# A change to a kernel

A Trainium2 kernel in raw Bass. Each change is traced through the code before it is run; then its result is given, and at the end why.

## The inputs

From the reference program:

~~~python
kernel_name = 'mk_lm_tower_d1_tok_ids1024_r4_835627'
~~~

The reference program's inputs, by name, type and shape:

~~~text
x: int32 [4, 512]
L0_tok_weight: float32 [256, 50257]
L0_tok_bias: float32 [256]
L0_attn_Wq: float32 [256, 128]
L0_attn_Wk: float32 [256, 128]
L0_attn_Wv: float32 [256, 256]
L0_attn_Wgk1: float32 [256, 16]
L0_attn_Wgk2: float32 [16, 128]
L0_attn_bgk2: float32 [128]
L0_attn_Wg: float32 [256, 256]
L0_attn_gnw: float32 [16]
L0_attn_Wo: float32 [256, 256]
L0_ffn_wq: float32 [256, 256]
L0_ffn_wk: float32 [256, 256]
L0_ffn_wv: float32 [256, 256]
L0_ffn_wo: float32 [256, 256]
L0_ffn_w_router: float32 [256, 8]
L0_ffn_wg: float32 [8, 256, 704]
L0_ffn_wu: float32 [8, 256, 704]
L0_ffn_wd: float32 [8, 704, 256]
L0_ffn_g1: float32 [256]
L0_ffn_g2: float32 [256]
~~~

## The kernel

This version passes the check below. Parts that the changes do not touch are left out, as marked.

~~~python
from contextlib import ExitStack
import numpy as np
import concourse.bass as bass
from concourse import mybir
ALU = mybir.AluOpType
ACT = mybir.ActivationFunctionType
AX = mybir.AxisListType
F32 = mybir.dt.float32
F16 = mybir.dt.float16
I32 = mybir.dt.int32
P = 128
B, T, D = 4, 512, 256
KC = D // P
TT = T // P
NT = B * TT
H = 16
DK, DV = 8, 16
# ... lines 18 to 21 left out
UH, U = 8, B * H // 8
VW = UH * (HD + 1) + 32 - (HD + 1)
ST = 64
X, HID, TOP = 8, 704, 2
HC = [(c * P, min(P, HID - c * P)) for c in range(-(-HID // P))]
XT = (NT * P * TOP + X * (P - 1)) // P
# ... lines 28 to 32 left out
def shape_constants():
# ... lines 34 to 42 left out
    rows = H * DK
    e_reset = np.ones((X, NT), np.float32)
    e_reset[:, 0] = 0
    f = lambda a: np.ascontiguousarray(a, np.float32)
    parts = [
# ... lines 48 to 53 left out
        ("rank8", f(np.broadcast_to(X - np.arange(X), (P, X)))),
        ("ereset", f(np.broadcast_to(e_reset.reshape(-1), (P, X * NT)))),
        ("xreset", f(np.broadcast_to(np.float32([0] + [1] * (X - 1)), (P, X)))),
# ... lines 57 to 62 left out
    first = [
        ("subreset", f(np.broadcast_to(gate, (P, T)))),
        ("headblock", f(np.arange(rows)[:, None] // DK == np.arange(H * DV)[None, :] // DV)),
        ("headmean", f((heads[:, None] == heads[None, :]) / DV)),
        ("headmask", f((np.arange(rows)[:, None] // DK) % HPG == np.arange(HPG)[None, :])),
    ]
    half = [
        ("ident16", np.eye(P)),
        ("future_k", np.where(i[None, :] > i[:, None], NEVER, 0)),
# ... lines 72 to 75 left out
    at, where = 0, {}
# ... lines 77 to 84 left out
        self.tensor, self.words, self.at = tensor, words, 0
# ... lines 86 to 113 left out
    def __init__(self, eng, sem, base=0):
        self.eng, self.sem, self.base, self.n = eng, sem, base, 0
# ... lines 116 to 119 left out
def linear_attention(nc, ctx, s):
# ... lines 121 to 135 left out
    ks = ar.take(TT, P)
# ... lines 137 to 148 left out
    ps, c = s.psum, s.const
# ... lines 150 to 154 left out
    sem = {n: ctx.enter_context(nc.semaphore("gla_" + n)) for n in names}
# ... lines 156 to 223 left out
    def _(eng):
# ... lines 225 to 232 left out
        def project(bank, w, n, name):
            for k in range(KC):
                m = eng.matmul(ps[0:n, bank, :], w[:, k, :], xT[:, k, :], start=k == 0, stop=k == KC - 1)
# ... lines 236 to 256 left out
        def chunks(b):
            eng.wait_ge(sem["v"], (b + 1) * TT)
            eng.wait_ge(sem["kst"], b + 1)
            for t in range(TT):
                m = eng.transpose(ps[:, 0, t * P:(t + 1) * P], ks[:, t, :], c("ident"))
# ... lines 262 to 266 left out
            def scores(t):
                for i, k in enumerate((ka, kb)):
# ... lines 269 to 278 left out
            for t in range(TT):
# ... lines 280 to 284 left out
                cols = slice(t * P, (t + 1) * P)
                for g in range(G):
                    eng.wait_ge(sem["att"], b * TT * G + t * G + g + 1)
                    for j in (0, 2, 1, 3):
                        pair = (g * HPG + j) // 2
                        rows = slice(32 * (pair % 4), 32 * (pair % 4) + 32)
                        m = eng.matmul(ps[rows, 4 + pair // 4, cols],
                                       vz[:, t, pair, 2 * (j % 2):2 * (j % 2) + 2, :].rearrange("p a d -> p (a d)"),
                                       att[:, g, j, :], start=j % 2 == 0, stop=True, skip_group_check=True)
                    m.then_inc(sem["used"], 1)
                if t:
                    eng.wait_ge(sem["sadd"], b * (TT - 1) + t)
                    for k in range(KC):
                        m = eng.matmul(ps[:, 4 + k, cols], state[:, t % 2, k * P:(k + 1) * P], qi[:, t, :],
                                       start=False, stop=True, skip_group_check=True)
# ... lines 300 to 327 left out
    def _(eng):
# ... lines 329 to 359 left out
        def queries_and_keys(b):
# ... lines 361 to 375 left out
            lo, hi = slice(0, SUB), slice(SUB, P)
# ... lines 377 to 381 left out
            o.after(eng.tensor_tensor(ks[:, :, hi], kp[:, :, hi], eo[:, :, hi], ALU.mult))
            eng.tensor_tensor(ks[:, :, lo], kb[:, :, lo], ei[:, :, P - 1:P].broadcast_to([P, TT, SUB]),
# ... lines 384 to 389 left out
            m.then_inc(sem["qx"], 1)
            o.after(eng.tensor_copy(qi[:, :, lo], qd[:, :, lo]))
            o.after(eng.tensor_tensor(qi[:, :, hi], qd[:, :, hi], ei[:, :, SUB - 1:SUB].broadcast_to([P, TT, SUB]),
                                      ALU.mult))
            o.after(eng.tensor_tensor(dec.unsqueeze(2), ei[:, :, SUB - 1:SUB], ei[:, :, P - 1:P], ALU.mult))
        def gate(b):
            for k in range(KC):
                eng.wait_ge(sem["th"], b * KC + k + 1)
                eng.scalar_tensor_tensor(sg[:, k, :], th, 1.0, ps[:, 6 + k, :], ALU.add, ALU.mult)\
                   .then_inc(sem["sg"], 1)
                eng.wait_ge(sem["sg"], b * KC + k + 1)
        def chunks(b):
            for t in range(TT):
                for g in range(G):
                    n = t * G + g
                    eng.wait_ge(sem["ap"], b * TT * G + n + 1)
                    if t:
                        eng.wait_ge(sem["used"], b * TT * G + n - G + 1)
                    eng.tensor_tensor(att[:, g, :, :], ps[:, g, :].rearrange("p (j n) -> p j n", j=HPG),
                                      spread(c("upto"), 1, HPG), ALU.mult).then_inc(sem["att"], 1)
                    if g == 1 and t < TT - 1:
                        eng.wait_ge(sem["sp"], b * (TT - 1) + t + 1)
                        own = dstate if t else state[:, 1, :]
                        m = eng.tensor_tensor(own, ps[:, 7, 0:D], c("headblock"), ALU.mult)
                        if t:
                            o.after(m)
                            m = eng.scalar_tensor_tensor(state[:, (t + 1) % 2, :], state[:, t % 2, :],
                                                         dec[:, t:t + 1], dstate, ALU.mult, ALU.add)
                        m.then_inc(sem["sadd"], 1)
                        eng.wait_ge(sem["sadd"], b * (TT - 1) + t + 1)
                if b + 1 < B and t == 1:
                    moments(b + 1)
                if b + 1 < B and t == 2:
                    layernorm(b + 1)
        def normalise(b):
            for k in range(KC):
                eng.wait_ge(sem["rinv"], b * KC + k + 1)
                o.after(eng.scalar_tensor_tensor(ogT[:, k, :], oT(k), s.gnw_half, ogT[:, k, :], ALU.mult, ALU.mult))
                eng.tensor_tensor(ogT[:, k, :], ogT[:, k, :], sg[:, k, :], ALU.mult).then_inc(sem["og"], 1)
        def add_outputs(b):
            for i in range(2):
                eng.wait_ge(sem["yp"], b * 2 + i + 1)
                hh = s.h[:, b * TT + 2 * i:b * TT + 2 * i + 2, :]
                eng.tensor_tensor(hh, hh, ps[:, 4 + i, :].rearrange("p (t d) -> p t d", t=2),
                                  ALU.add).then_inc(sem["h"], 1)
        moments(0)
        layernorm(0)
        gate_bias(0)
        for b in range(B):
            queries_and_keys(b)
            gate(b)
            if b:
                add_outputs(b - 1)
            chunks(b)
            if b + 1 < B:
                gate_bias(b + 1)
            normalise(b)
        add_outputs(B - 1)
def softmax_attention(nc, ctx, s):
    ar = Arena(s.scratch, s.scratch_words)
    x = ar.take(TT, D)
    heads = ar.take(TT, D)
    n1T = ar.take(KC, T)
    oT = ar.take(KC, T)
    nT = oT
    qk = ar.take(2, 2 * UH * HD)
    rot = ar.take(2 * UH * HD)
    sq = ar.take(TT, UH, ST, dtype=F16)
    sk = ar.take(TT, UH, ST, dtype=F16)
    qT = ar.take(2, UH // 2, T, dtype=F16)
    kT = ar.take(2, UH // 2, T, dtype=F16)
    va = ar.take(2, TT, VW)
    vh = va[:, :, :, 0:UH * (HD + 1)].rearrange("p u t (h d) -> p u t h d", h=UH)
    pT = ar.take(2, 10 * P)
    oq = ar.take(T)
    mx = ar.take(TT, UH)
    rden = ar.take(TT, 4)
    stats, mv, rn = ar.take(TT, 6), ar.take(B, TT, 2), ar.take(B, 2, TT)
    ssq, r2 = ar.take(TT), ar.take(TT)
    junk = ar.take(D)
# ... lines 470 to 476 stand in the diff
             "n2", "nTp", "nT", "lp", "lg", "split", "w0", "w1", "dve", "act", "pool"]
    sem = {n: ctx.enter_context(nc.semaphore("att_" + n)) for n in names}
    block = ctx.enter_context(nc.Block())
    has_next = lambda u: u + 1 < U
    new_sequence = lambda u: u >= 0 and u % 2 == 0 and u // 2 + 1 < B
    closing = lambda u: u >= 2 and u % 2 == 0
    routing_turn = lambda u: u >= 3 and u % 2
    @block.gpsimd
    def _(eng):
        o = Order(eng, sem["pool"])
        def split(n):
            eng.wait_ge(sem[f"w{n % 2}"], 16 * (n // 2 + 1))
            w, w16 = stage[:, n % 2, :], (s.wg, s.wu)[n % 2]
            o.after(eng.tensor_scalar(w, w, W_SCALE, None, ALU.mult))
            o.after(eng.tensor_copy(w16[:, n // 2, 0, :], w))
            eng.tensor_tensor(w16[:, n // 2, 1, :], w, w16[:, n // 2, 0, :], ALU.subtract).then_inc(sem["split"], 1)
        def norm_factors(b):
            eng.wait_ge(sem["mv"], b + 1)
            eng.tensor_scalar(rn[:, b, 0, :], mv[:, b, :, 1], 1e-5, None, ALU.add).then_inc(sem["pool"], 1)
            eng.tensor_scalar(rn[:, b, 1, :], mv[:, b, :, 1], 1.0 + 1e-6, 1e-11, ALU.mult, ALU.add)\
               .then_inc(sem["pool"], 1)
            o.n += 2
            eng.wait_ge(sem["pool"], o.n)
            r = rn[:, b].rearrange("p a t -> p (a t)")
            eng.tensor_tensor(r, r, c("powers")[:, 0:2 * TT], ALU.pow).then_inc(sem["rn"], 1)
        def rms_factors(b):
            eng.wait_ge(sem["ssq"], (b + 1) * TT)
            o.after(eng.tensor_scalar(r2, ssq, 1.0 / D, 1e-6, ALU.mult, ALU.add))
            eng.tensor_tensor(r2, r2, c("powers")[:, 0:TT], ALU.pow).then_inc(sem["r2"], 1)
        chunks = iter(range(2 * X * KC))
        def splits(n):
            for _ in range(n):
                split(next(chunks))
        norm_factors(0)
        for u in range(-1, U):
            splits(1 if u in (-1, U - 1) else 2)
            if new_sequence(u):
                norm_factors(u // 2 + 1)
            splits(1 if u in (-1, U - 1) else 2)
            if closing(u):
                rms_factors(u // 2 - 1)
        rms_factors(B - 1)
    @block.sync
    def _(eng):
        def store_tokens(b):
            eng.wait_ge(sem["n2"], (b + 1) * TT)
            eng.dma_start(s.tokens[b * TT * P:(b + 1) * TT * P, :].rearrange("(t p) d -> p t d", p=P),
                          s.n2[:, b * TT:(b + 1) * TT, :]).then_inc(s.tokens_out, 16)
        for n in range(2 * X * KC):
            if n >= 2:
                eng.wait_ge(sem["split"], n - 1)
            eng.dma_start(stage[:, n % 2, :], s.wgu_dram[n % 2][n // 2]).then_inc(sem[f"w{n % 2}"], 16)
            if n in (18, 26):
                store_tokens((n - 18) // 8)
        store_tokens(2)
        for b in range(3):
            eng.wait_ge(s.tokens_out, 16 * (b + 1))
            eng.wait_ge(sem["nTp"], (b + 1) * KC)
            for n in (2 * b, 2 * b + 1):
                s.load_down(eng, n)
        store_tokens(3)
    @block.scalar
    def _(eng):
        o = Order(eng, sem["act"])
        def n1_out(b, k):
            eng.wait_ge(sem["n1Tp"], b * KC + k + 1)
            eng.activation(n1T[:, k, :], ps[:, STK, :], ACT.Copy).then_inc(sem["n1T"], 1)
        def v_and_high(u, t):
            n = u * TT + t
            eng.wait_ge(sem["qkr"], n + 1)
            if u >= 2:
                eng.wait_ge(sem["pv"], (u - 1) * UH)
            hv = lambda a: a.rearrange("p (h d) -> p h d", d=HD)
            eng.activation(vh[:, u % 2, t, :, 0:HD], hv(ps[:, MAXB + t % 2, 2 * UH * HD:3 * UH * HD]), ACT.Copy)\
               .then_inc(sem["va"], 1)
            eng.wait_ge(sem["rope"], n + 1)
            if u:
                eng.wait_ge(sem["s2Tp"], u * 2)
            two = lambda a: a.rearrange("p h (j d) -> p h j d", d=HD)
            q, k = hv(qk[:, t % 2, 0:UH * HD]), hv(qk[:, t % 2, UH * HD:2 * UH * HD])
# ... lines 557 to 560 left out
        def stacks_out(u, t):
            eng.wait_ge(sem["sTp"], u * TT + t + 1)
            both = ps[:, STK, :].bitcast(F16).rearrange("p (s a n) -> p s a n", s=2, n=P)
            for i, dst in enumerate((qT, kT)):
                eng.activation(dst[:, u % 2, :, t * P:(t + 1) * P], both[:, i], ACT.Copy).then_inc(sem["stT"], 1)
        def shifted_q_out(u, ts):
            for t in ts:
                eng.wait_ge(sem["s2Tp"], u * 2 + t // 2 + 1)
                two = ps[:, (TAIL, STK)[t // 2], :].bitcast(F16).rearrange("p (s a n) -> p s a n", s=2, n=P)
                eng.activation(qT[:, u % 2, :, t * P:(t + 1) * P], two[:, t % 2], ACT.Copy).then_inc(sem["q2T"], 1)
        def exponentials(u, h):
            n = u * UH + h
# ... lines 573 to 584 left out
            if name == "oT" and b:
                eng.wait_ge(sem["lp"], b)
            if name == "nT":
                eng.wait_ge(sem["yp"], (b + 1) * 2)
            eng.activation(oT[:, k, :], ps[:, TAIL, :], ACT.Copy).then_inc(sem[name], 1)
        def squares(b):
            eng.wait_ge(sem["g"], (b + 1) * 2)
            for t in range(TT):
                eng.activation(junk, x[:, t, :], ACT.Square, accum_out=ssq[:, t:t + 1]).then_inc(sem["ssq"], 1)
                eng.wait_ge(sem["ssq"], b * TT + t + 1)
        def turn(u):
            def step(h):
                if u >= 0:
                    exponentials(u, h)
            step(0)
            if u >= 1:
                quad_out(2 * u - 1)
            step(1)
            if has_next(u):
                v_and_high(u + 1, 0)
                v_and_high(u + 1, 1)
            step(2)
            if has_next(u):
                stacks_out(u + 1, 0)
            if closing(u):
                tail_out("oT", u // 2 - 1, 0)
            step(3)
            if has_next(u):
                stacks_out(u + 1, 1)
            if closing(u):
                tail_out("oT", u // 2 - 1, 1)
            if routing_turn(u):
                tail_out("nT", (u - 3) // 2, 0)
            step(4)
            if u >= 0:
                quad_out(2 * u)
            if routing_turn(u):
                tail_out("nT", (u - 3) // 2, 1)
            if has_next(u):
                v_and_high(u + 1, 2)
                v_and_high(u + 1, 3)
            step(5)
            if has_next(u):
                stacks_out(u + 1, 2)
            step(6)
            if has_next(u):
                stacks_out(u + 1, 3)
            step(7)
            if new_sequence(u):
                n1_out(u // 2 + 1, 0)
            if closing(u):
                squares(u // 2 - 1)
            if new_sequence(u):
                n1_out(u // 2 + 1, 1)
            if has_next(u):
                shifted_q_out(u + 1, range(TT))
        for k in range(KC):
            n1_out(0, k)
        for u in range(-1, U):
            turn(u)
        quad_out(2 * U - 1)
        for k in range(KC):
            tail_out("oT", B - 1, k)
        squares(B - 1)
        for k in range(KC):
            tail_out("nT", B - 1, k)
    @block.tensor
    def _(eng):
        eng.wait_ge(s.att_w_in, s.att_w_n - 1)
        def n1_up(b, k):
            eng.wait_ge(sem["n1"], (b + 1) * TT)
            if k:
                eng.wait_ge(sem["n1T"], b * KC + k)
            elif b:
                eng.wait_ge(sem["stT"], 2 * (2 * b) * TT)
            for t in range(TT):
                m = eng.transpose(ps[:, STK, t * P:(t + 1) * P], s.n2[:, b * TT + t, k * P:(k + 1) * P], c("ident"))
            m.then_inc(sem["n1Tp"], 1)
        def project(u, t):
            n = u * TT + t
# ... lines 665 to 671 stand in the diff
            for k in range(KC):
                m = eng.matmul(ps[:, MAXB + t % 2, 0:3 * UH * HD], n1T[:, k, t * P:(t + 1) * P],
                               w[:, k, :, u % 2, :], start=k == 0, stop=k == KC - 1)
            m.then_inc(sem["pj"], 1)
        def stack_up(u, t):
            n = u * TT + t
            eng.wait_ge(sem["stk"], n + 1)
            if t:
                eng.wait_ge(sem["stT"], 2 * n)
            for i, stack in enumerate((sq, sk)):
                for a in range(UH // 2):
                    at_word = (i * UH // 2 + a) * P // 2
# ... lines 684 to 702 stand in the diff
                if t == 0:
                    eng.wait_ge(sem["stT"], 2 * (u + 1) * TT)
                    eng.wait_ge(sem["n1T"], min((u + 1) // 2 + 1, B) * KC)
                for a in range(UH // 2):
                    at_word = (t % 2 * UH // 2 + a) * P // 2
                    m = eng.transpose(ps[:, (TAIL, STK)[t // 2], at_word:at_word + P // 2].bitcast(F16),
                                      sq[:, t, 2 * a:2 * a + 2, :].rearrange("p h d -> p (h d)"), s.ident16)
                if t % 2:
                    m.then_inc(sem["s2Tp"], 1)
        def scores(u, h):
            n = u * UH + h
            rows = slice((h % 2) * ST, (h % 2 + 1) * ST)
            if n:
                eng.wait_ge(sem["exp"], n)
            spot = lambda kt, w: ps[:, at[kt] // 4, at[kt] % 4 * P:(at[kt] % 4 + w) * P]
            for kt in range(TT):
                eng.matmul(spot(kt, TT - kt), kT[rows, u % 2, h // 2, kt * P:(kt + 1) * P],
                           qT[rows, u % 2, h // 2, kt * P:T], start=kt != 3, stop=True, skip_group_check=True)
            for kt in range(TT):
                m = eng.matmul(spot(kt, 1), s.ident16, s.future_q, start=False, stop=True, skip_group_check=True)
            m.then_inc(sem["pp"], 1)
        def weighted_values(u, h):
            n, j = u * UH + h, h % 4
            eng.wait_ge(sem["exp"], n + 1)
            if j == 0 and n:
                eng.wait_ge(sem["oq"], n // 4)
            for kt in range(TT):
                m = eng.matmul(ps[32 * j:32 * j + 32, OUT, kt * P:T],
                               va[:, u % 2, kt, h * (HD + 1):h * (HD + 1) + 32],
                               pT[:, n % 2, at[kt] * P:(at[kt] + TT - kt) * P],
                               start=kt == 0, stop=True, skip_group_check=True)
            m.then_inc(sem["pv"], 1)
        def queries_back(quad):
            eng.wait_ge(sem["oq"], quad + 1)
            if quad:
                eng.wait_ge(sem["on"], quad)
            for t in range(TT):
                m = eng.transpose(ps[:, TAIL, t * P:(t + 1) * P], oq[:, t * P:(t + 1) * P], c("ident"))
            m.then_inc(sem["oqTp"], 1)
        def heads_up(b, k):
            eng.wait_ge(sem["on"], 4 * (b + 1))
            if k:
                eng.wait_ge(sem["oT"], b * KC + k)
            for t in range(TT):
                m = eng.transpose(ps[:, TAIL, t * P:(t + 1) * P], heads[:, t, k * P:(k + 1) * P], c("ident"))
            m.then_inc(sem["oTp"], 1)
        def output_projection(b, i):
            eng.wait_ge(sem["oT"], (b + 1) * KC)
            for t in (2 * i, 2 * i + 1):
                for k in range(KC):
                    m = eng.matmul(ps[:, TAIL, (t % 2) * D:(t % 2 + 1) * D], oT[:, k, t * P:(t + 1) * P],
                                   s.wo[:, k, :], start=k == 0, stop=k == KC - 1)
            m.then_inc(sem["yp"], 1)
        def n2_up(b, k):
            eng.wait_ge(sem["n2"], (b + 1) * TT)
            if k:
                eng.wait_ge(sem["nT"], b * KC + k)
            for t in range(TT):
                m = eng.transpose(ps[:, TAIL, t * P:(t + 1) * P], s.n2[:, b * TT + t, k * P:(k + 1) * P], c("ident"))
            m.then_inc(sem["nTp"], 1)
        def router(b):
            eng.wait_ge(sem["nT"], (b + 1) * KC)
            for t in range(TT):
                for k in range(KC):
                    m = eng.matmul(ps[:, TAIL, t * X:(t + 1) * X], nT[:, k, t * P:(t + 1) * P], s.wr[:, k, :],
                                   start=k == 0, stop=k == KC - 1)
            m.then_inc(sem["lp"], 1)
        def turn(u):
            last = (u - 3) // 2
            def step(h):
                if u >= 0:
                    if h < UH - 1:
                        scores(u, h + 1)
                    weighted_values(u, h)
            if has_next(u):
                project(u + 1, 0)
            if u >= 0:
                eng.wait_ge(sem["q2T"], (u + 1) * TT)
                scores(u, 0)
            if has_next(u):
                project(u + 1, 1)
            step(0)
            if u >= 1:
                queries_back(2 * u - 1)
            step(1)
            if closing(u):
                heads_up(u // 2 - 1, 0)
            if has_next(u):
                stack_up(u + 1, 0)
                project(u + 1, 2)
                project(u + 1, 3)
            step(2)
            if closing(u):
                heads_up(u // 2 - 1, 1)
            if routing_turn(u):
                eng.wait_ge(sem["on"], 2 * u)
                n2_up(last, 0)
            if has_next(u):
                stack_up(u + 1, 1)
            step(3)
            if closing(u):
                output_projection(u // 2 - 1, 0)
# ... lines 805 to 814 stand in the diff
                if routing_turn(u):
                    eng.wait_ge(sem["nT"], (last + 1) * KC)
# ... lines 817 to 826 stand in the diff
            if routing_turn(u):
                eng.wait_ge(sem["on"], 2 * u + 1)
# ... lines 829 to 843 stand in the diff
                if u >= 0:
                    eng.wait_ge(sem["on"], 2 * u + 1)
                if closing(u):
                    eng.wait_ge(sem["g"], (u // 2) * 2)
# ... lines 848 to 854 stand in the diff
        eng.wait_ge(s.att_w_in, s.att_w_n)
        for u in range(-1, U):
            turn(u)
        eng.wait_ge(sem["lg"], B - 1)
        queries_back(2 * U - 1)
        for k in range(KC):
            heads_up(B - 1, k)
        for i in range(2):
            if i:
                eng.wait_ge(sem["g"], (B - 1) * 2 + 1)
            output_projection(B - 1, i)
        eng.wait_ge(sem["g"], B * 2)
        for k in range(KC):
            n2_up(B - 1, k)
        router(B - 1)
    @block.vector
    def _(eng):
        eng.wait_ge(s.att_w_in, s.att_w_n - 1)
        o = Order(eng, sem["dve"])
        v3 = lambda a: a.rearrange("p (h d) -> p h d", d=HD)
        half = HD // 2
        def moments(b):
            for t in range(TT):
                eng.bn_stats(stats[:, t, :], s.h[:, b * TT + t, :]).then_inc(sem["dve"], 1)
            o.n += TT
            eng.wait_ge(sem["dve"], o.n)
            for t in range(TT):
                m = eng.bn_aggr(mv[:, b, t, :], stats[:, t, :])
                if t < TT - 1:
                    m.then_inc(sem["dve"], 1)
            o.n += TT - 1
            m.then_inc(sem["mv"], 1)
            eng.wait_ge(sem["mv"], b + 1)
            eng.wait_ge(sem["dve"], o.n)
        def normalised(b, factor, out, done):
            for t in range(TT):
                eng.tensor_scalar(out[:, t, :], s.h[:, b * TT + t, :], mv[:, b, t, 0:1], rn[:, b, factor, t:t + 1],
                                  ALU.subtract, ALU.mult).then_inc(sem[done], 1)
        def rmsnormed(b):
            eng.wait_ge(sem["rn"], b + 1)
            normalised(b, 1, s.n2[:, b * TT:(b + 1) * TT, :], "n1")
        def rotate(u, t):
            n = u * TT + t
            eng.wait_ge(sem["pj"], n + 1)
            if n >= 2:
                eng.wait_ge(sem["hi"], 2 * (n - 1))
            qkp = v3(ps[:, MAXB + t % 2, 0:2 * UH * HD])
            cos, sin = (c(name)[:, t * HD:(t + 1) * HD] for name in ("cos", "sin"))
            o.after(eng.tensor_tensor(v3(qk[:, t % 2]), qkp, spread(cos, 1, 2 * UH), ALU.mult))
            o.after(eng.tensor_tensor(v3(rot)[:, :, 0:half], qkp[:, :, half:HD], spread(sin[:, 0:half], 1, 2 * UH),
                                      ALU.mult))
            eng.tensor_tensor(v3(rot)[:, :, half:HD], qkp[:, :, 0:half], spread(sin[:, half:HD], 1, 2 * UH),
                              ALU.mult).then_inc(sem["qkr"], 1)
            eng.wait_ge(sem["qkr"], n + 1)
            eng.tensor_tensor(qk[:, t % 2], qk[:, t % 2], rot, ALU.add).then_inc(sem["rope"], 1)
            eng.wait_ge(sem["rope"], n + 1)
        def low_halves(u, t):
            n = u * TT + t
            eng.wait_ge(sem["hi"], 2 * n + 2)
            o.after(eng.memset(sq[:, t, :, 3 * HD:3 * HD + 1], 0.0))
            o.after(eng.scalar_tensor_tensor(sq[:, t, :, 2 * HD:3 * HD], v3(qk[:, t % 2, 0:UH * HD]), HD ** -0.5,
                                             sq[:, t, :, 0:HD], ALU.mult, ALU.subtract))
# ... lines 917 to 929 stand in the diff
                   .then_inc(sem["neg"], 1)
                eng.wait_ge(sem["neg"], u * TT + t + 1)
        def divided(quad):
            eng.wait_ge(sem["oqTp"], quad + 1)
            out = ps[:, TAIL, :].rearrange("p (t h d) -> p t h d", t=TT, h=4)
            o.after(eng.reciprocal(rden.unsqueeze(3), out[:, :, :, HD:HD + 1]))
            if quad >= 4:
                eng.wait_ge(sem["oTp"], quad // 4 * KC)
            q = quad % 4
            hq = heads[:, :, q * 4 * HD:(q + 1) * 4 * HD].rearrange("p t (h d) -> p t h d", h=4)
            eng.tensor_tensor(hq, out[:, :, :, 0:HD], spread(rden, 3, HD), ALU.mult).then_inc(sem["on"], 1)
            eng.wait_ge(sem["on"], quad + 1)
        def layernormed(b):
            eng.wait_ge(sem["ssq"], b * TT)
            normalised(b, 0, x, "x")
        def add_attention(b, i):
            eng.wait_ge(sem["yp"], b * 2 + i + 1)
            eng.wait_ge(sem["x"], (b + 1) * TT)
            x2 = x[:, 2 * i:2 * i + 2, :]
            eng.tensor_tensor(x2, x2, ps[:, TAIL, :].rearrange("p (t d) -> p t d", t=2), ALU.add)\
               .then_inc(sem["g"], 1)
            eng.wait_ge(sem["g"], b * 2 + i + 1)
        def n2_and_h(b):
            hb = s.h[:, b * TT:(b + 1) * TT, :]
            o.after(eng.tensor_tensor(hb, hb, x, ALU.add))
            eng.wait_ge(sem["r2"], b + 1)
            for t in range(TT):
                eng.scalar_tensor_tensor(s.n2[:, b * TT + t, :], x[:, t, :], r2[:, t:t + 1], s.g2,
                                         ALU.mult, ALU.mult).then_inc(sem["n2"], 1)
            eng.wait_ge(sem["n2"], (b + 1) * TT)
        def logits(b):
            eng.wait_ge(sem["lp"], b + 1)
            eng.tensor_copy(s.logits[:, b * TT:(b + 1) * TT, :],
                            ps[:, TAIL, 0:TT * X].rearrange("p (t x) -> p t x", t=TT)).then_inc(sem["lg"], 1)
        def turn(u):
            if has_next(u):
                rotate(u + 1, 0)
                rotate(u + 1, 1)
            if u >= 1:
                divided(2 * u - 1)
            if has_next(u):
                low_halves(u + 1, 0)
                low_halves(u + 1, 1)
            if routing_turn(u):
                n2_and_h((u - 3) // 2)
            if new_sequence(u):
                moments(u // 2 + 1)
            if has_next(u):
                rotate(u + 1, 2)
                rotate(u + 1, 3)
            if closing(u):
                layernormed(u // 2 - 1)
# ... lines 982 to 1009 stand in the diff
            m = eng.tensor_scalar(s.wqkv[:, k, :], s.wqkv[:, k, :], s.g1[:, k:k + 1], None, ALU.mult)
            if k < KC - 1:
                o.after(m)
        m.then_inc(s.att_w_in, 1)
        o.after(eng.memset(sq[:, :, :, 3 * HD:ST], 0.0))
        o.after(eng.memset(sk[:, :, :, 3 * HD:ST], 0.0))
        o.after(eng.memset(sk[:, :, :, 3 * HD:3 * HD + 1], 1.0))
        for u in range(2):
            o.after(eng.memset(va[:, u, :, UH * (HD + 1):VW], 0.0))
            o.after(eng.memset(vh[:, u, :, :, HD:HD + 1], 1.0))
        for u in range(-1, U):
            turn(u)
        divided(2 * U - 1)
        layernormed(B - 1)
        for i in range(2):
            add_attention(B - 1, i)
        n2_and_h(B - 1)
        logits(B - 1)
def routing(nc, ctx, s):
    ar = Arena(s.scratch, s.scratch_words)
    ar.at = s.wd_words
    tx = lambda: ar.take(NT, X)
    eq, one1, one2, lg2, both, pref, tot = (tx() for _ in range(7))
    m1, m2, pick, w1s, w2s = (ar.take(NT) for _ in range(5))
    incl, excl, tot_e = ar.take(X, NT), ar.take(X, NT), ar.take(X, NT)
    n_t, end_t = ar.take(X), ar.take(X)
    free = Arena(s.wqkv[:, :, :].rearrange("p k n -> p (k n)"), KC * 3 * D)
    slot, col, row = ar.take(TOP, NT), ar.take(TOP, NT), ar.take(TOP, NT)
    slot_i, col_i = (ar.take(TOP * NT).bitcast(I32).rearrange("p (i t) -> p i t", i=TOP) for _ in range(2))
    in_row = ar.take(TOP * NT, P, dtype=F16)
    in_tile = free.take(TOP * NT, XT, dtype=F16)
    cmp_t, own = free.take(XT, X), free.take(XT)
    token1, second, spare = (free.take(XT) for _ in range(3))
    tiles_i = ar.tensor[:, ar.at:ar.at + X].bitcast(I32)
    ps, c = s.psum, s.const
    names = ["both", "cnt", "in", "src", "e", "we", "dve", "pad", "scaled", "hi", "lo_dve", "lo_pool"]
    sem = {n: ctx.enter_context(nc.semaphore("route_" + n)) for n in names}
    block = ctx.enter_context(nc.Block())
    @block.vector
    def _(eng):
        o = Order(eng, sem["dve"])
        eng.wait_ge(s.tokens_out, 16 * 3)
        for n in range(DQ - 1, STAGES, DQ):
            eng.memset(s.stage[HC[-1][1]:P, n, DC - 1, :], 0.0).then_inc(sem["pad"], 1)
        thirds = iter(range(DQ - 1, X * DQ, DQ))
        def low_parts(k):
            for _ in range(k):
                n = next(thirds)
                eng.wait_ge(sem["hi"], n + 1)
                eng.scalar_tensor_tensor(s.wd[:, n * DC:(n + 1) * DC, 1, :], s.stage[:, n % STAGES], W_SCALE,
                                         s.wd[:, n * DC:(n + 1) * DC, 0, :], ALU.mult, ALU.subtract)\
                   .then_inc(sem["lo_dve"], 1)
        def first_of_the_largest(values, top, onehot):
            o.after(eng.tensor_reduce(top, values, AX.X, ALU.max))
            o.after(eng.tensor_tensor(eq, values, spread(top, 2, X), ALU.is_equal))
            o.after(eng.tensor_tensor(eq, eq, spread(c("rank8"), 1, NT), ALU.mult))
            o.after(eng.tensor_reduce(pick, eq, AX.X, ALU.max))
            o.after(eng.tensor_tensor(onehot, eq, spread(pick, 2, X), ALU.is_equal))
        lg = s.logits[:, :, :]
        first_of_the_largest(lg, m1, one1)
        o.after(eng.scalar_tensor_tensor(lg2, one1, -3e38, lg, ALU.mult, ALU.add))
        first_of_the_largest(lg2, m2, one2)
        eng.tensor_tensor(both, one1, one2, ALU.add).then_inc(sem["both"], 1)
        eng.tensor_tensor(w2s, m2, m1, ALU.subtract).then_inc(sem["e"], 1)
        low_parts(2)
        eng.wait_ge(sem["we"], 1)
        o.after(eng.tensor_scalar(w1s, w2s, 1.0, None, ALU.add))
        o.after(eng.reciprocal(s.w[:, 0, :], w1s))
        o.after(eng.tensor_tensor(s.w[:, 1, :], w2s, s.w[:, 0, :], ALU.mult))
        eng.wait_ge(sem["cnt"], 1)
        o.after(eng.tensor_copy(pref, ps[:, 0, 0:NT * X].rearrange("p (t e) -> p t e", e=X)))
        o.after(eng.tensor_copy(tot_e, ps[:, 1, 0:NT * X].rearrange("p (t e) -> p e t", e=X)))
        o.after(eng.tensor_tensor_scan(incl.rearrange("p e t -> p (e t)"), c("ereset"),
                                       tot_e.rearrange("p e t -> p (e t)"), 0.0, ALU.mult, ALU.add))
        o.after(eng.tensor_tensor(excl, incl, tot_e, ALU.subtract))
        o.after(eng.tensor_scalar(tiles_i, incl[:, :, NT - 1], P - 1.0, None, ALU.add))
        o.after(eng.tensor_scalar(tiles_i, tiles_i, 7, None, ALU.arith_shift_right))
        o.after(eng.tensor_copy(n_t, tiles_i))
        low_parts(1)
        o.after(eng.tensor_tensor_scan(end_t, c("ones")[:, 0:X], n_t, 0.0, ALU.mult, ALU.add))
        o.after(eng.tensor_tensor(cmp_t, spread(end_t, 1, XT), spread(c("count")[:, 0:XT], 2, X), ALU.is_le))
        o.after(eng.tensor_reduce(own, cmp_t, AX.X, ALU.add))
        o.after(eng.tensor_scalar(s.expert[:, :], own, X - 1.0, None, ALU.min))
# ... lines 1093 to 1097 left out
        for i, onehot in enumerate((one1, one2)):
            o.after(eng.tensor_tensor(lg2, onehot, pref, ALU.mult))
            o.after(eng.tensor_reduce(slot[:, i, :], lg2, AX.X, ALU.add))
# ... lines 1101 to 1107 left out
        for i in range(TOP):
            part = slice(i * NT, (i + 1) * NT)
# ... lines 1110 to 1124 left out
        low_parts(X - 6)
    @block.scalar
    def _(eng):
# ... lines 1128 to 1142 left out
        high_parts(range(4, X * DQ))
    @block.gpsimd
    def _(eng):
        for n in range(X * DQ):
# ... lines 1147 to 1151 left out
    def _(eng):
        eng.wait_ge(sem["both"], 1)
        rhs = both.rearrange("p t e -> p (t e)")
        eng.matmul(ps[:, 0, 0:NT * X], c("before"), rhs, start=True, stop=True)
        eng.matmul(ps[:, 1, 0:NT * X], c("ones"), rhs, start=True, stop=True).then_inc(sem["cnt"], 1)
# ... lines 1157 to 1163 left out
    def _(eng):
        for n in range(STAGES, X * DQ):
# ... lines 1166 to 1171 left out
def experts(nc, ctx, s):
    ar = Arena(s.scratch, s.scratch_words)
    ar.at = s.wd_words
# ... lines 1175 to 1181 left out
    ps, c = s.psum, s.const
    names = ["x0", "x1", "xTp", "xTh", "xT", "gp", "sil", "hid", "hTp", "hTh", "lo4", "hT", "yp", "y", "out0", "out1"]
    sem = {n: ctx.enter_context(nc.semaphore("exp_" + n)) for n in names}
# ... lines 1185 to 1215 left out
    def _(eng):
# ... lines 1217 to 1221 left out
        def down(j, e, first=False):
# ... lines 1223 to 1226 left out
            for q, (_, size) in enumerate(HC):
# ... lines 1228 to 1233 left out
        def expert(j):
            return eng.value_load(s.expert[0:1, bass.ds(j, 1)], min_val=0, max_val=X - 1)
        def tile(j, r, nth, first=False, last=False):
# ... lines 1237 to 1240 left out
            for u in range(2):
                if not first:
                    eng.wait_ge(sem["hid"], 2 * j - 1 + u)
                for which, w in enumerate((s.wg, s.wu)):
# ... lines 1245 to 1257 left out
            for q, (h0, n) in enumerate(HC):
# ... lines 1259 to 1347 left out
def build(nc, a, out):
    s = Shared()
    with ExitStack() as ctx:
        sb = lambda name, shape, dt=F32: ctx.enter_context(nc.sbuf_tensor(name, shape, dt))
        sem = lambda name: ctx.enter_context(nc.semaphore(name))
        s.psum = ctx.enter_context(nc.psum_tensor("psum", [P, 8, 512], F32))
# ... lines 1354 to 1372 left out
        s.wg, s.wu = (sb(n, [P, X * KC, 2, HID], F16) for n in ("w_gate", "w_up"))
        s.wd_words = X * len(HC) * D
# ... lines 1375 to 1399 left out
        s.logits = sb("logits", [P, NT, X])
        s.wqkv, s.wo, s.wr = w3("wqkv", 3 * D), w3("wo", D), w3("wr", X)
        s.g1_t = sb("g1", [P, KC]); s.g1 = s.g1_t[:, :]
        s.g2_t = sb("g2", [P, D]); s.g2 = s.g2_t[:, :]
        s.ident16, s.future_k, s.future_q = (tables[n] for n in ("ident16", "future_k", "future_q"))
# ... lines 1405 to 1412 left out
        def load_attention_weights(eng):
            for i, name in enumerate(("wq", "wk", "wv")):
# ... lines 1415 to 1484 left out
~~~

## The check

Each version is built for the chip and then run in the instruction-level simulator with its race detector on. The run must end, and the outputs must be finite and agree with the reference within bounds. A version can fail by a data race, a semaphore race, a deadlock, NaN or inf, wrong values, a read of memory that it has not written, or a refusal by the build. The simulator fills memory that was never written with NaN and refuses most reads of bytes that still belong to an earlier tile.

## Change 1, to the kernel above

~~~diff
--- before.py
+++ after.py
@@ -470,7 +470,13 @@
     stage = ar.take(2, HID)
     ps, c = s.psum, s.const
     OUT, TAIL, MAXB, STK = 3, 4, 5, 7
-    HALVES = range(UH // 2), range(UH // 2, UH)
+    FILLS = []
+    for t in range(TT):
+        n = min(UH // 2, TT // (t + 1))
+        FILLS.append([range(h + odd, h + 2 * n, 2) for h in range(0, UH, 2 * n) for odd in range(2)])
+    BEFORE = [sum(len(f) for f in FILLS[:t]) for t in range(TT + 1)]
+    filling = lambda u, t, k: u * BEFORE[TT] + BEFORE[t] + k
+    half_of = lambda t, i: range(i * len(FILLS[t]) // 2, (i + 1) * len(FILLS[t]) // 2)
     at = {0: 0, 1: 4, 3: 7, 2: 8}
     names = ["mv", "rn", "n1", "n1Tp", "n1T", "pj", "va", "qkr", "rope", "hi", "stk", "sTp", "stT", "mp", "mx",
              "neg", "s2Tp", "q2T", "pp", "exp", "pv", "oq", "oqTp", "on", "oTp", "oT", "yp", "x", "g", "ssq", "r2",
@@ -665,7 +671,7 @@
             if t == 0:
                 eng.wait_ge(sem["n1T"], (u // 2 + 1) * KC)
                 if u:
-                    eng.wait_ge(sem["mx"], u * TT * UH)
+                    eng.wait_ge(sem["mx"], filling(u, 0, 0))
             if t >= 2:
                 eng.wait_ge(sem["va"], n - 1)
             w = s.wqkv.rearrange("p k (j g n) -> p k j g n", j=3, g=2)
@@ -684,19 +690,21 @@
                     m = eng.transpose(ps[:, STK, at_word:at_word + P // 2].bitcast(F16),
                                       stack[:, t, 2 * a:2 * a + 2, :].rearrange("p h d -> p (h d)"), s.ident16)
             m.then_inc(sem["sTp"], 1)
-        def max_scores(u, t, hs):
+        def max_scores(u, t, ks):
             eng.wait_ge(sem["stT"], 2 * (u * TT + t + 1))
-            for h in hs:
-                n = (u * TT + t) * UH + h
-                if t == 0 and h < 2:
+            for k in ks:
+                n, width = filling(u, t, k), (t + 1) * P
+                if t == 0 and k < 2:
                     eng.wait_ge(sem["va"], (u + 1) * TT)
                 else:
                     eng.wait_ge(sem["mx"], n - 1)
-                rows, bank = slice(h % 2 * ST, (h % 2 + 1) * ST), MAXB + n % 2
-                eng.matmul(ps[:, bank, 0:(t + 1) * P], qT[rows, u % 2, h // 2, t * P:(t + 1) * P],
-                           kT[rows, u % 2, h // 2, 0:(t + 1) * P], start=True, stop=True)
-                eng.matmul(ps[:, bank, t * P:(t + 1) * P], s.ident16, s.future_k,
-                           start=False, stop=True, skip_group_check=True).then_inc(sem["mp"], 1)
+                for i, h in enumerate(FILLS[t][k]):
+                    rows, out = slice(h % 2 * ST, (h % 2 + 1) * ST), ps[:, MAXB + k % 2, i * width:(i + 1) * width]
+                    eng.matmul(out, qT[rows, u % 2, h // 2, t * P:(t + 1) * P], kT[rows, u % 2, h // 2, 0:width],
+                               start=True, stop=True, skip_group_check=True)
+                    m = eng.matmul(out[:, t * P:], s.ident16, s.future_k, start=False, stop=True,
+                                   skip_group_check=True)
+                m.then_inc(sem["mp"], 1)
         def shifted_q(u, ts):
             for t in ts:
                 eng.wait_ge(sem["neg"], u * TT + t + 1)
@@ -805,10 +813,10 @@
             if routing_turn(u):
                 n2_up(last, 1)
             if has_next(u):
-                max_scores(u + 1, 0, HALVES[0])
+                max_scores(u + 1, 0, half_of(0, 0))
             step(4)
             if has_next(u):
-                max_scores(u + 1, 0, HALVES[1])
+                max_scores(u + 1, 0, half_of(0, 1))
             if u >= 0:
                 if closing(u):
                     eng.wait_ge(sem["g"], (u // 2 - 1) * 2 + 1)
@@ -817,10 +825,10 @@
                 queries_back(2 * u)
             if has_next(u):
                 stack_up(u + 1, 2)
-                max_scores(u + 1, 1, HALVES[0])
+                max_scores(u + 1, 1, half_of(1, 0))
             step(5)
             if has_next(u):
-                max_scores(u + 1, 1, HALVES[1])
+                max_scores(u + 1, 1, half_of(1, 1))
             if closing(u):
                 eng.wait_ge(sem["on"], 2 * u + 1)
                 output_projection(u // 2 - 1, 1)
@@ -829,15 +837,15 @@
                 router(last)
             if has_next(u):
                 stack_up(u + 1, 3)
-                max_scores(u + 1, 2, HALVES[0])
+                max_scores(u + 1, 2, half_of(2, 0))
             step(6)
             if new_sequence(u):
                 n1_up(u // 2 + 1, 0)
             if has_next(u):
-                max_scores(u + 1, 2, HALVES[1])
+                max_scores(u + 1, 2, half_of(2, 1))
             step(7)
             if has_next(u):
-                max_scores(u + 1, 3, HALVES[0])
+                max_scores(u + 1, 3, half_of(3, 0))
             if new_sequence(u):
                 n1_up(u // 2 + 1, 1)
             if has_next(u):
@@ -848,7 +856,7 @@
                 if routing_turn(u):
                     eng.wait_ge(sem["lg"], last + 1)
                 shifted_q(u + 1, (0, 1))
-                max_scores(u + 1, 3, HALVES[1])
+                max_scores(u + 1, 3, half_of(3, 1))
                 shifted_q(u + 1, (2, 3))
         for k in range(KC):
             n1_up(0, k)
@@ -917,13 +925,13 @@
             eng.tensor_tensor(sk[:, t, :, HD:2 * HD], v3(qk[:, t % 2, UH * HD:2 * UH * HD]), sk[:, t, :, 0:HD],
                               ALU.subtract).then_inc(sem["stk"], 1)
             eng.wait_ge(sem["stk"], n + 1)
-        def maxima(u, t, hs):
-            for h in hs:
-                n = (u * TT + t) * UH + h
+        def maxima(u, t, ks):
+            for k in ks:
+                n, hs = filling(u, t, k), FILLS[t][k]
                 eng.wait_ge(sem["mp"], n + 1)
-                eng.tensor_reduce(mx[:, t, h:h + 1], ps[:, MAXB + n % 2, 0:(t + 1) * P], AX.X, ALU.max)\
-                   .then_inc(sem["mx"], 1)
-            if hs[-1] == UH - 1:
+                of_heads = ps[:, MAXB + k % 2, 0:len(hs) * (t + 1) * P].rearrange("p (h n) -> p h n", h=len(hs))
+                eng.tensor_reduce(mx[:, t, hs.start:hs.stop:2], of_heads, AX.X, ALU.max).then_inc(sem["mx"], 1)
+            if ks.stop == len(FILLS[t]):
                 eng.wait_ge(sem["mx"], n + 1)
                 eng.wait_ge(sem["sTp"], u * TT + t + 1)
                 eng.tensor_scalar(sq[:, t, :, 3 * HD:3 * HD + 1], mx[:, t, :].unsqueeze(2), -1.0, None, ALU.mult)\
@@ -982,28 +990,28 @@
             if closing(u):
                 add_attention(u // 2 - 1, 0)
             if has_next(u):
-                maxima(u + 1, 0, HALVES[0])
+                maxima(u + 1, 0, half_of(0, 0))
                 low_halves(u + 1, 2)
                 low_halves(u + 1, 3)
-                maxima(u + 1, 0, HALVES[1])
+                maxima(u + 1, 0, half_of(0, 1))
             if new_sequence(u):
                 rmsnormed(u // 2 + 1)
             if has_next(u):
-                maxima(u + 1, 1, HALVES[0])
+                maxima(u + 1, 1, half_of(1, 0))
             if u >= 0:
                 divided(2 * u)
             if has_next(u):
-                maxima(u + 1, 1, HALVES[1])
-                maxima(u + 1, 2, HALVES[0])
+                maxima(u + 1, 1, half_of(1, 1))
+                maxima(u + 1, 2, half_of(2, 0))
             if closing(u):
                 add_attention(u // 2 - 1, 1)
             if has_next(u):
-                maxima(u + 1, 2, HALVES[1])
-                maxima(u + 1, 3, HALVES[0])
+                maxima(u + 1, 2, half_of(2, 1))
+                maxima(u + 1, 3, half_of(3, 0))
             if routing_turn(u):
                 logits((u - 3) // 2)
             if has_next(u):
-                maxima(u + 1, 3, HALVES[1])
+                maxima(u + 1, 3, half_of(3, 1))
         moments(0)
         rmsnormed(0)
         for k in range(KC):
~~~

### Trace

1. The hunks in order.
 - Setup: `HALVES` becomes `FILLS`, `BEFORE`, `filling`, `half_of`. They index fills of PSUM banks 5 and 6 (`MAXB`).
 - `project`: the wait on `mx` becomes `filling(u, 0, 0)`.
 - `max_scores`: several heads go in one bank at `i * width`, with one `mp` increment per fill and the bank from `k % 2`.
 - PE `turn`: arguments become `half_of(t, i)`.
 - `maxima`: one reduction per fill into `mx[:, t, hs.start:hs.stop:2]`, one `mx` increment, and a new end test.
 - DVE `turn`: arguments become `half_of(t, i)`.

2. Tables. With UH = 8 and TT = 4, `n = min(UH // 2, TT // (t + 1))` gives 4, 2, 1, 1.
 - t = 0: `range(0,8,2)`, `range(1,8,2)`.
 - t = 1: `range(0,4,2)`, `range(1,4,2)`, `range(4,8,2)`, `range(5,8,2)`.
 - t = 2 and 3: eight ranges of one head each, heads 0 to 7 in order.
 - `BEFORE` is [0, 2, 6, 14, 22].
 - Each t covers all eight heads exactly once. The largest stop is 8, so the slice never leaves the 8 columns of `mx`.
 - `half_of`: t = 0 gives range(0,1) and range(1,2). t = 1 gives 0..1 and 2..3. t = 2, 3 give 0..3 and 4..7. No half is empty, so `n` is always bound after the loop in `maxima`.

3. Does a fill fit one bank? Widths are 4·128 = 512, 2·256 = 512, 384 and 512 fp32 columns. Each is at most 512, the limit of one bank, and each matmul stays inside it.

4. Does the bank choice agree with the two-deep wait? The bank is `MAXB + k % 2`, while the wait counts `n = filling(u, t, k)`. All entries of `BEFORE` are even and 22u is even, so k and n have one parity. Fill n−2 is therefore the last user of that bank.
 - `eng.wait_ge(sem["mx"], n - 1)` asks for fills 0..n−2 to be reduced. At u = 0, t = 1, k = 0: n = 2, wait 1, fill 0 read bank 5.
 - At t = 2, k = 0: n = 6, wait 5, fill 4 (bank 5) reduced.
 - At t = 3, k = 7, u = 1: n = 43, wait 42, fill 41 (bank 6) reduced.
 - The reuse is ordered across the t boundaries too.

5. First fills of a unit. `if t == 0 and k < 2` covers both fills of t = 0 and waits for `va` at `(u + 1) * TT`. In `v_and_high`, ACT waits `qkr` before the copy that increments `va`, so both DVE's reads of the projection and ACT's are done. The preceding unit's reductions are covered by `project(u, 0)`, which waits `filling(u, 0, 0)` = 22u, exactly the number of fills in units 0..u−1. For u = 1 that is 22, with fills 0..21 done. PE then issues in order, so `project(u, 1)` into bank 6 is covered as well.

6. Written bits with several starts in a bank. Does the second head's `start=True` destroy the first head? For t = 0, k = 0: head 0 writes columns 0:128 with start, then the mask accumulates on columns 0:128. Head 2 starts, clearing the bits of the bank, and writes 128:256. The Trainium skill's PSUM page says that a first matmul clears bits and not data, and that only open groups are hurt. Head 0 has already received its mask, and nothing accumulates there again. Head 2's mask meets the bits head 2 just set. For t = 1, `out[:, t * P:]` is the last 128 of 256 columns, where the diagonal block lies. The order is correct.

7. Row tiles. Heads with odd h use rows 64:128 and even heads rows 0:64. Could two different row tiles write one bank at the same time? Each fill holds heads of one parity, and in every list index k has the parity of `odd`, so bank 5 sees rows 0:64 and bank 6 rows 64:128. The mask matmul through `s.ident16` spans all 128 rows and overlaps either tile, so it is no disjoint row tile. For t = 0, fill 0 followed by fill 1 changes both the row group and the bank. Grouping mixed parities would have raised a question; this does not.

8. Completion signal. `m.then_inc(sem["mp"], 1)` sits on the last mask matmul of the fill. The Trainium skill's TensorE page states that matmuls start and complete in program order, so the one increment covers all the matmuls of the fill. DVE waits `mp` ≥ n + 1, and 22 increments per unit meet 22 waits. Only PE increments `mp`, only DVE increments `mx`.

9. Reduction operands. `of_heads` is [P, len, (t+1)P] over contiguous PSUM fp32, the sole tensor input. The output is [P, len] in SBUF with step 2. `mx[:, t, 1:8:2]` selects 1, 3, 5, 7, matching `i` to `FILLS[t][k]`. A single head gives 1:2:2, one element. After the last fill, `eng.wait_ge(sem["mx"], n + 1)` makes DVE wait for all reductions before `mx[:, t, :]` is read; for t = 0, n + 1 = 22u + 2. The end test `ks.stop == len(FILLS[t])` is true only for half 1: 2, 4, 8, 8. The `neg` wait that follows also separates that read from the next unit's writes of `mx`.

10. Does the coarser counting close a cycle? In turn u, PE fill 1 waits only for `stT` and `va`. Fill 3 (t = 1, half 0) needs fill 1, which DVE reduces after `low_halves(u + 1, 3)`. That wants `hi` from ACT's `v_and_high(u + 1, 3)`, which follows `quad_out(2 * u)`, fed by weighted values PE issued through step 3. No part wants PE past fill 1.
 Fills 4 and 5 need fills 2 and 3, which DVE does before `divided(2 * u)`; that one wants `queries_back(2 * u)`, earlier on PE. Fills 10..13 need 8..11; between 9 and 10 on DVE stands `add_attention(…, 1)`, whose `output_projection(…, 1)` PE has issued before `stack_up(u + 1, 3)`. Fill 19 needs fill 17, and fill 20 needs 18, behind `logits`, whose `router` is also earlier on PE. No cycle.

11. Do weaker `mx` waits drop an ordering that something relied on? Formerly the t = 1 second half could imply that DVE had passed `divided(2 * u)`; now fills 4 and 5 imply only fill 3. The following TAIL writers wait for themselves: `output_projection(…, 1)` and `router(last)` on `on` ≥ 2u + 1, and `shifted_q` on `on`, `g` or `lg` before the (0, 1) tiles.
 In STK, `stack_up` waits `stT`, `n1_up` waits `stT` or `n1T`, and `shifted_q` at t = 0 waits both. `sq` is rewritten in its negative-max column only after `sTp`, and `shifted_q` waits `neg`. ACT's overwrite of `qT` follows `s2Tp`, which completes after earlier matmuls; the fills 18..21 still behind `shifted_q(u + 1, (0, 1))` read tile 3 of `qT`, while ACT writes tiles 0 and 1 until the second `s2Tp`.

12. The bodies of `exponentials` and `quad_out` are partly left out; whether they wait on `mx` or `mp` cannot be told, and no printed line suggests it.

13. Weighing: no fault was found. The riskiest new access is the second head's `start=True` in a bank still holding an unread head. It is closed by each head's mask matmul preceding the next start, with `m.then_inc(sem["mp"], 1)` last. Bank reuse is closed by `wait_ge(sem["mx"], n - 1)` with even `BEFORE`. The forecast is a pass.

Verdict before the run: it passes the check (chance of passing: 90 in 100).

### Result

The version passed the check.

## Why change 1 passed

A near version failed with a data race:

~~~text
PsumBankConflict: PSUM bank conflict (core 0): PE WRITE(psum) and the earlier PE WRITE(psum) both use PSUM bank 5, partitions 0-31, and nothing orders them: the earlier instruction is PE instruction #617 and engine PE is only synchronized with PE instructions through #616. PSUM collision: two Tensor Engine matmuls from different row tiles (stationary operands at SBUF partitions 0 and 64, tiling mode 64x128) write the same PSUM bank quadrant (partitions 0-127 and 0-127) without ordering. The PE array runs different row tiles of one tiling mode concurrently; on trn2 this is NRT error 1004 (PSUM_COLLISION) at 4 or more fp32 columns per matmul and silently wrong sums at 1-2 columns.
[cut]
~~~

From that version to this one (the hunks that bear on the fault; 5 others are left out):

~~~diff
--- before.py
+++ after.py
@@ -471,8 +471,11 @@
     ps, c = s.psum, s.const
     OUT, TAIL, MAXB, STK = 3, 4, 5, 7
-    HALVES = range(UH // 2), range(UH // 2, UH)
-    SHARE = [min(UH // 2, TT // (t + 1)) for t in range(TT)]
-    FILLED = [sum(UH // n for n in SHARE[:t]) for t in range(TT + 1)]
-    filling = lambda u, t, h: u * FILLED[TT] + FILLED[t] + h // SHARE[t]
+    FILLS = []
+    for t in range(TT):
+        n = min(UH // 2, TT // (t + 1))
+        FILLS.append([range(h + odd, h + 2 * n, 2) for h in range(0, UH, 2 * n) for odd in range(2)])
+    BEFORE = [sum(len(f) for f in FILLS[:t]) for t in range(TT + 1)]
+    filling = lambda u, t, k: u * BEFORE[TT] + BEFORE[t] + k
+    half_of = lambda t, i: range(i * len(FILLS[t]) // 2, (i + 1) * len(FILLS[t]) // 2)
     at = {0: 0, 1: 4, 3: 7, 2: 8}
     names = ["mv", "rn", "n1", "n1Tp", "n1T", "pj", "va", "qkr", "rope", "hi", "stk", "sTp", "stT", "mp", "mx",
@@ -688,19 +691,19 @@
                                       stack[:, t, 2 * a:2 * a + 2, :].rearrange("p h d -> p (h d)"), s.ident16)
             m.then_inc(sem["sTp"], 1)
-        def max_scores(u, t, hs):
+        def max_scores(u, t, ks):
             eng.wait_ge(sem["stT"], 2 * (u * TT + t + 1))
-            for h in hs:
-                n, i = filling(u, t, h), h % SHARE[t]
-                if t == 0 and h == 0:
+            for k in ks:
+                n, width = filling(u, t, k), (t + 1) * P
+                if t == 0 and k < 2:
                     eng.wait_ge(sem["va"], (u + 1) * TT)
-                elif i == 0 and n - 1 > filling(u, 0, 0):
+                else:
                     eng.wait_ge(sem["mx"], n - 1)
-                rows, bank, width = slice(h % 2 * ST, (h % 2 + 1) * ST), MAXB + n % 2, (t + 1) * P
-                eng.matmul(ps[:, bank, i * width:(i + 1) * width], qT[rows, u % 2, h // 2, t * P:(t + 1) * P],
-                           kT[rows, u % 2, h // 2, 0:width], start=True, stop=True, skip_group_check=True)
-                m = eng.matmul(ps[:, bank, i * width + t * P:(i + 1) * width], s.ident16, s.future_k,
-                               start=False, stop=True, skip_group_check=True)
-                if i == SHARE[t] - 1:
-                    m.then_inc(sem["mp"], 1)
+                for i, h in enumerate(FILLS[t][k]):
+                    rows, out = slice(h % 2 * ST, (h % 2 + 1) * ST), ps[:, MAXB + k % 2, i * width:(i + 1) * width]
+                    eng.matmul(out, qT[rows, u % 2, h // 2, t * P:(t + 1) * P], kT[rows, u % 2, h // 2, 0:width],
+                               start=True, stop=True, skip_group_check=True)
+                    m = eng.matmul(out[:, t * P:], s.ident16, s.future_k, start=False, stop=True,
+                                   skip_group_check=True)
+                m.then_inc(sem["mp"], 1)
         def shifted_q(u, ts):
             for t in ts:
@@ -923,11 +926,11 @@
                               ALU.subtract).then_inc(sem["stk"], 1)
             eng.wait_ge(sem["stk"], n + 1)
-        def maxima(u, t, hs):
-            for h in hs[::SHARE[t]]:
-                n, share = filling(u, t, h), SHARE[t]
+        def maxima(u, t, ks):
+            for k in ks:
+                n, hs = filling(u, t, k), FILLS[t][k]
                 eng.wait_ge(sem["mp"], n + 1)
-                of_heads = ps[:, MAXB + n % 2, 0:share * (t + 1) * P].rearrange("p (h n) -> p h n", h=share)
-                eng.tensor_reduce(mx[:, t, h:h + share], of_heads, AX.X, ALU.max).then_inc(sem["mx"], 1)
-            if hs[-1] == UH - 1:
+                of_heads = ps[:, MAXB + k % 2, 0:len(hs) * (t + 1) * P].rearrange("p (h n) -> p h n", h=len(hs))
+                eng.tensor_reduce(mx[:, t, hs.start:hs.stop:2], of_heads, AX.X, ALU.max).then_inc(sem["mx"], 1)
+            if ks.stop == len(FILLS[t]):
                 eng.wait_ge(sem["mx"], n + 1)
                 eng.wait_ge(sem["sTp"], u * TT + t + 1)
~~~

The riskiest point is several heads sharing one PSUM bank, because `rows = slice(h % 2 * ST, (h % 2 + 1) * ST)` puts even heads on row tile 0 and odd heads on row tile 64. The line that keeps it right is `FILLS.append([range(h + odd, h + 2 * n, 2) ...])`. Each fill holds heads of one parity, and `MAXB + k % 2` sends even fills to bank 5 and odd fills to bank 6. Reuse of a bank by later fills of a unit is ordered by `eng.wait_ge(sem["mx"], n - 1)`; the first two fills of a unit rest on the `va` wait and on the `mx` wait in `project`.

The near version grouped by `h // SHARE[t]` with `i = h % SHARE[t]`. At t = 0 heads 0 to 3 shared bank 5, and at t = 1 heads 0 and 1 did. Its `mx` wait ran only at `i == 0`, so nothing stood between the heads but the mask matmul. The message reports that collision: row tiles at partitions 0 and 64, bank 5, unordered. Likely the pair is heads 0 and 1 of a first fill; the message names no heads.

The rule is in the message and in the skill's PSUM page: different row tiles of one tiling mode may not write one bank × quadrant at once, and software must order them. The old kernel put one head in a bank, with an `mx` wait before reuse.

The trace in hindsight. The forecast was right. Step 7 decided it, by checking that every fill has one parity and that k carries that parity; the near version's failure confirms that mixed parities collide. One clause of step 11 is too broad: `stack_up` waits `stT` only under `if t:`. At t = 0 the reuse of STK rests on PE's earlier waits, on `q2T` before `scores(u, 0)` and on `n1T` in `project`, which the change left alone. Recounting gives `BEFORE` = [0, 2, 6, 14, 22], widths of 512, 512, 384 and 512 columns, and fill 43 waiting for 42. The pass settles, for the simulator, the cycle check of step 10, the weaker waits of step 11 and the repeated starts of step 6. Step 12 and the `quad_out` part of step 10 rested on left-out lines. The chip was not run.

To carry over. When several small-K matmuls are packed into one PSUM bank, list the stationary operand's start partition for each and keep different row tiles of one tiling mode out of the same bank × quadrant unless a wait or an explicit drain orders them; a full-height matmul between them did not count as one for this checker.
